# A change to a kernel

A Trainium2 kernel in Tile. Each change is traced through the code before it is run; then its result is given, and at the end why.

## The kernel

This version passes the check below.

~~~python
import math
from collections import defaultdict
from contextlib import ExitStack
from functools import partial
import concourse.bass as bass
import concourse.tile as tile
from concourse import mybir
from concourse.bass import ts
from concourse.masks import make_identity
from concourse._compat import with_exitstack
F32 = mybir.dt.float32
U32 = mybir.dt.uint32
I32 = mybir.dt.int32
AF = mybir.ActivationFunctionType
ALU = mybir.AluOpType
AX = mybir.AxisListType
PSUM = bass.MemoryType.PSUM
P = 128
THETA = 10000.0
SCALE_BASE = 64
NEG = -1.0e30
HIGHEST = 3.0e38
@with_exitstack
def kernel_body(
    ctx: ExitStack,
    tc: tile.TileContext,
    x: bass.AP,
    w_q: bass.AP,
    w_k: bass.AP,
    w_v: bass.AP,
    w_o: bass.AP,
    gate_w: bass.AP,
    w_gate_up: bass.AP,
    w_down: bass.AP,
    sh_gate_up: bass.AP,
    sh_down: bass.AP,
    rope: bass.AP,
    out: bass.AP,
):
    nc = tc.nc
    ET = mybir.EngineType
    B, S, D = x.shape
    HD = rope.shape[1]
    NH = w_q.shape[1] // HD
    NKV = w_k.shape[1] // HD
    GRP = NH // NKV
    E = gate_w.shape[0]
    I = w_down.shape[1]
    SI = sh_down.shape[0]
    K = 2
    assert HD == P and S % P == 0 and S <= 512 and D % P == 0
    NC = D // P
    NQ = S // P
    NT = B * NQ
    HQ = NQ // 2
    SCALE = 1.0 / math.sqrt(HD)
    NB = NT * K + E - 1
    NB0 = NT * K + E // 2
    IB = P // 2
    IA = I - IB
    assert IA <= P <= I and P == 2 * IB
    NS = -(-SI // P)
    SC = -(-SI // NS)
    xf = x.flatten_outer_dims().rearrange("(n p) d -> p n d", p=P)
    of = out.flatten_outer_dims().rearrange("(n p) d -> p n d", p=P)
    xs_d = tc.dram_tile([NB * P, D], F32, name="xs_d")
    ys_d = tc.dram_tile([NB * P, D], F32, name="ys_d")
    s_d = tc.dram_tile([(B - 1) * S, D], F32, name="s_d")
    sf_d = s_d.rearrange("(n p) d -> p n d", p=P)
    VH, EH = NKV * HD // 2, E // 2
    VW = VH + EH
    v_d = tc.dram_tile([(B - 1) * S, 2 * VW], F32, name="v_d")
    pt_d = [tc.dram_tile([P, NQ * (NQ + 1) // 2 * P], F32, name=f"pt_d{k}") for k in range(2)]
    vf_d = v_d.rearrange("(n p) (h v) -> p n h v", p=P, h=2)
    const = ctx.enter_context(tc.tile_pool(name="const", bufs=1))
    keep = ctx.enter_context(tc.tile_pool(name="keep", bufs=1))
    small = ctx.enter_context(tc.tile_pool(name="small", bufs=3))
    wat = ctx.enter_context(tc.tile_pool(name="wat", bufs=1))
    w2 = ctx.enter_context(tc.tile_pool(name="w2", bufs=2))
    ps_pr = ctx.enter_context(tc.tile_pool(name="ps_pr", bufs=2, space=PSUM))
    ps_sc = ctx.enter_context(tc.tile_pool(name="ps_sc", bufs=2, space=PSUM))
    ps_tr = ctx.enter_context(tc.tile_pool(name="ps_tr", bufs=2, space=PSUM))
    ps_o = ctx.enter_context(tc.tile_pool(name="ps_o", bufs=1, space=PSUM))
    ps_s = ctx.enter_context(tc.tile_pool(name="ps_s", bufs=1, space=PSUM))
    xn = keep.tile([P, NT, D], F32, name="xn")
    xnT = keep.tile([P, NC, NT * P], F32, name="xnT")
    s_sb = keep.tile([P, NQ, D], F32, name="s_sb")
    mv = keep.tile([P, NQ, 2], F32, name="mv")
    rstd = keep.tile([P, NT], F32, name="rstd")
    mean = keep.tile([P, NT], F32, name="mean")
    wts = keep.tile([P, K, NT], F32, name="wts")
    slot = keep.tile([P, K, NT], U32, name="slot")
    blk = keep.tile([1, NB + 1], I32, name="blk")
    hT_all = [keep.tile([P, 2, P], F32, name=f"hT{k}") for k in range(2)]
    wk = wat.tile([P, NC, NKV * HD], F32, name="wk")
    wq = wat.tile([P, NC, NH * HD], F32, name="wq")
    wo = wat.tile([P, NH, D], F32, name="wo")
    rp = wat.tile([P, 4, S], F32, name="rp")
    sgu = wat.tile([P, NC, 2 * SI], F32, name="sgu")
    sd = wat.tile([P, NS, D], F32, name="sd")
    rt_stack, fe_stack = ExitStack(), ExitStack()
    rt = rt_stack.enter_context(tc.tile_pool(name="rt", bufs=1))
    gw = rt.tile([E, D], F32, name="gw")
    wv = rt.tile([P, NC, 2, VW], F32, name="wv")
    def load_wq(q, engine=nc.sync):
        return engine.dma_start(
            wq[:, :, ts(q, GRP * HD)],
            w_q[:, ts(q, GRP * HD)].rearrange("(c p) n -> p c n", p=P),
        )
    def behind(first, *loads):
        for i in loads:
            tc.add_manual_dep(
                i.ins, first.ins.name,
                mybir.DependencyInfo(
                    mybir.DependencyClass.Sync, mybir.DependencyReason.SCHED_ONLY
                ),
                reason="pace",
            )
    for n in range(NQ):
        (nc.sync, nc.scalar)[n % 2].dma_start(xn[:, n, :], xf[:, n, :])
    nc.sync.dma_start(wk, w_k.rearrange("(c p) n -> p c n", p=P))
    load_wq(0)
    nc.sync.dma_start(rp[:, 2:], rope[2:].rearrange("k p s -> p k s"))
    nc.sync.dma_start(gw, gate_w)
    for k in range(2):
        nc.sync.dma_start(
            wv[:, :, k, :VH], w_v[:, ts(k, VH)].rearrange("(c p) n -> p c n", p=P)
        )
    nc.sync.dma_start(rp[:, :2], rope[:2].rearrange("k p s -> p k s"))
    nc.sync.dma_start(sgu, sh_gate_up.rearrange("(c p) j -> p c j", p=P))
    load_wq(1)
    for b in range(1, B):
        nc.sync.dma_start(xn[:, ts(b, NQ), :], xf[:, ts(b, NQ), :])
    def zeros(a, lo, hi):
        return nc.gpsimd.dma_start(
            a[lo * P : hi * P, :].rearrange("(b p) d -> p b d", p=P),
            zero.unsqueeze(1).to_broadcast([P, hi - lo, D]),
        )
    def load_wo(q):
        return nc.gpsimd.dma_start(
            wo[:, ts(q, GRP), :],
            w_o[ts(q, GRP * HD), :].rearrange("(h p) n -> p h n", p=P),
        )
    def load_last():
        for c in range(NS):
            m = min(SC, SI - c * SC)
            nc.gpsimd.dma_start(sd[:m, c, :], sh_down[c * SC : c * SC + m, :])
        return zeros(ys_d, NB0, NB)
    zero = const.tile([P, D], F32, name="zero")
    nc.gpsimd.memset(zero, 0.0)
    ident = const.tile([P, P], F32, name="ident")
    make_identity(nc, ident)
    mask = wat.tile([P, S], F32, name="mask")
    nc.gpsimd.memset(mask, 0.0)
    nc.gpsimd.affine_select(
        out=mask, in_=mask, compare_op=ALU.is_ge, fill=NEG,
        base=S - P, pattern=[[-1, S]], channel_multiplier=1,
    )
    QU = P // GRP
    mask4 = wat.tile([P, S], F32, name="mask4")
    nc.gpsimd.memset(mask4, 0.0)
    nc.gpsimd.affine_select(
        out=mask4[:QU], in_=mask4[:QU], compare_op=ALU.is_ge, fill=NEG,
        base=S - QU, pattern=[[-1, S]], channel_multiplier=1,
    )
    for h in range(1, GRP):
        nc.gpsimd.tensor_copy(mask4[ts(h, QU), S - QU :], mask4[:QU, S - QU :])
    eps_t = const.tile([P, 1], F32, name="eps_t")
    nc.gpsimd.memset(eps_t, 1e-5)
    for hT in hT_all:
        nc.gpsimd.memset(hT[:IB, 1, :], 0.0)
    iota_e = rt.tile([P, E], F32, name="iota_e")
    nc.gpsimd.iota(
        iota_e, pattern=[[1, E]], base=0, channel_multiplier=0,
        allow_small_or_imprecise_dtypes=True,
    )
    before = rt.tile([P, P], F32, name="before")
    nc.gpsimd.memset(before, 1.0)
    nc.gpsimd.affine_select(
        out=before, in_=before, compare_op=ALU.is_gt, fill=0.0,
        base=0, pattern=[[1, P]], channel_multiplier=-1,
    )
    ones = rt.tile([P, P], F32, name="ones")
    nc.gpsimd.memset(ones, 1.0)
    steps = rt.tile([P, NT], F32, name="steps")
    nc.gpsimd.iota(
        steps, pattern=[[P, NT]], base=0, channel_multiplier=0,
        allow_small_or_imprecise_dtypes=True,
    )
    iota_b = rt.tile([1, NB], F32, name="iota_b")
    nc.gpsimd.iota(
        iota_b, pattern=[[1, NB]], base=0, channel_multiplier=0,
        allow_small_or_imprecise_dtypes=True,
    )
    def norm_first():
        r = rstd[:, :NQ]
        nc.scalar.activation(r[:, 0:1], eps_t, AF.Sqrt)
        for n in range(NQ):
            st = small.tile([P, nc.vector.BN_STATS_DIM], F32, name="st")
            nc.vector.bn_stats(st, xn[:, n, :])
            nc.vector.bn_aggr(mv[:, n, :], st)
            if n % HQ == HQ - 1:
                h = slice(n + 1 - HQ, n + 1)
                nc.scalar.activation(r[:, h], mv[:, h, 1], AF.Sqrt, bias=eps_t)
        for n in range(NQ):
            if n % HQ == 0:
                nc.vector.reciprocal(r[:, n : n + HQ], r[:, n : n + HQ])
            nc.vector.tensor_scalar(
                xn[:, n, :], xn[:, n, :], mv[:, n, 0:1], rstd[:, n : n + 1],
                ALU.subtract, ALU.mult,
            )
    def stats_of(n):
        for f, a in ((AF.Copy, mean), (AF.Square, rstd)):
            junk = rt.tile([P, D], F32, name="junk")
            kw = dict(scale=-1.0 / D) if f == AF.Copy else dict(bias=mean[:, n : n + 1])
            nc.scalar.activation(junk, xn[:, n, :], f, accum_out=a[:, n : n + 1], **kw)
    def halved(a, t, w, total):
        while w > 1:
            w //= 2
            o = t[:, :, :w] if w > 1 else total.unsqueeze(2)
            nc.gpsimd.tensor_add(o, a[:, :, :w], a[:, :, w : 2 * w])
            a = t
    def stats_of_last():
        b = B - 1
        x, m = xn[:, ts(b, NQ), :], mean[:, ts(b, NQ)]
        t = rt.tile([P, NQ, D // 2], F32, name="halves")
        d = rt.tile([P, NQ, D], F32, name="differences")
        halved(x, t, D, m)
        nc.gpsimd.tensor_scalar_mul(m, m, -1.0 / D)
        for n in range(NQ):
            nc.gpsimd.tensor_scalar_add(d[:, n, :], x[:, n, :], m[:, n : n + 1])
        nc.gpsimd.tensor_mul(d, d, d)
        halved(d, t, D, rstd[:, ts(b, NQ)])
    def deviations():
        r = rstd[:, NQ:]
        nc.scalar.activation(r, r, AF.Sqrt, bias=eps_t, scale=1.0 / D)
    def norms():
        r, m = rstd[:, NQ:], mean[:, NQ:]
        nc.vector.reciprocal(r, r)
        nc.gpsimd.tensor_mul(m, m, r)
        for n in range(NQ, NT):
            nc.gpsimd.tensor_scalar(
                xn[:, n, :], xn[:, n, :], rstd[:, n : n + 1], mean[:, n : n + 1],
                ALU.mult, ALU.add,
            )
    def turn(b, c):
        tp = ps_tr.tile([P, S], F32, name="tp")
        for t in range(NQ):
            nc.tensor.transpose(tp[:, ts(t, P)], xn[:, b * NQ + t, ts(c, P)], ident)
        nc.scalar.copy(xnT[:, c, ts(b, S)], tp)
    def turn_first():
        tps = [ps_tr.tile([P, S], F32, name="tp") for _ in range(NC)]
        for t in range(NQ):
            for c in range(NC):
                nc.tensor.transpose(tps[c][:, ts(t, P)], xn[:, t, ts(c, P)], ident)
        for c in range(NC):
            copy = (nc.scalar.copy, nc.vector.tensor_copy)[c % 2]
            paced.append(copy(xnT[:, c, :S], tps[c]))
    upto = rt.tile([P, E, E], F32, name="upto")
    nc.gpsimd.memset(upto, 1.0)
    nc.gpsimd.affine_select(
        out=upto, in_=upto, compare_op=ALU.is_ge, fill=0.0,
        base=0, pattern=[[1, E], [-1, E]], channel_multiplier=0,
    )
    full = [P, NT, E]
    lg = rt.tile(full, F32, name="r_lg")
    top = rt.tile([P, NT], F32, name="r_top")
    tot = rt.tile([P, NT], F32, name="r_tot")
    m8 = rt.tile([P, NT, 8], F32, name="r_m8")
    i8 = rt.tile([P, NT, 8], U32, name="r_i8")
    idx = rt.tile([P, NT, 8], F32, name="r_idx")
    pick = [rt.tile(full, F32, name=f"r_p{k}") for k in range(K)]
    both = rt.tile(full, F32, name="junk")
    run = rt.tile(full, F32, name="r_run")
    pos = rt.tile(full, F32, name="r_pos")
    def router_weights():
        tp = ps_tr.tile([P, S], F32, name="tp")
        for c in range(NC):
            nc.tensor.transpose(tp[:, ts(c, E)], gw[:, ts(c, P)], ident[:E, :E])
        nc.scalar.copy(
            wv[:, :, :, VH:], tp[:, : NC * E].rearrange("p (c h e) -> p c h e", c=NC, h=2)
        )
    def route_exp(b):
        r, shape = ts(b, NQ), [P, NQ, E]
        nc.vector.tensor_reduce(top[:, r], lg[:, r, :], AX.X, ALU.max)
        nc.vector.tensor_tensor(
            lg[:, r, :], lg[:, r, :], top[:, r].unsqueeze(2).to_broadcast(shape), ALU.subtract
        )
        nc.scalar.activation(lg[:, r, :], lg[:, r, :], AF.Exp)
    def route_top(b, h):
        r, shape = ts(b, NQ), [P, NQ, E]
        if h == 0:
            nc.vector.tensor_reduce(tot[:, r], lg[:, r, :], AX.X, ALU.add)
            nc.vector.reciprocal(tot[:, r], tot[:, r])
            nc.vector.tensor_tensor(
                lg[:, r, :], lg[:, r, :], tot[:, r].unsqueeze(2).to_broadcast(shape), ALU.mult
            )
        for n in range(b * NQ + h * HQ, b * NQ + (h + 1) * HQ):
            nc.vector.max(m8[:, n, :], lg[:, n, :])
            nc.vector.max_index(i8[:, n, :], m8[:, n, :], lg[:, n, :])
    def route_pick(b):
        r, shape = ts(b, NQ), [P, NQ, E]
        nc.vector.tensor_copy(idx[:, r, :], i8[:, r, :])
        ie = iota_e.unsqueeze(1).to_broadcast(shape)
        for k in range(K):
            nc.vector.tensor_copy(wts[:, k, r], m8[:, r, k])
            nc.vector.tensor_tensor(
                pick[k][:, r, :], ie, idx[:, r, k : k + 1].to_broadcast(shape), ALU.is_equal
            )
        nc.vector.tensor_add(both[:, r, :], pick[0][:, r, :], pick[1][:, r, :])
        for n in range(b * NQ, (b + 1) * NQ):
            if n:
                nc.vector.tensor_add(run[:, n, :], run[:, n - 1, :], both[:, n, :])
            else:
                nc.vector.tensor_copy(run[:, n, :], both[:, n, :])
    def route_slots():
        nc.gpsimd.tensor_sub(pos, run, both)
        cn = ps_tr.tile([P, 2, E], F32, name="tp")
        nc.tensor.matmul(cn[:, 0, :], before, run[:, NT - 1, :], start=True, stop=True)
        nc.tensor.matmul(cn[:, 1, :], ones, run[:, NT - 1, :], start=True, stop=True)
        cnt = rt.tile([P, 2, E], F32, name="r_cnt")
        nc.scalar.copy(cnt, cn)
        yield
        sq = [P, E, NT]
        cmp = rt.tile(sq, F32, name="gw")
        nc.vector.tensor_tensor(
            cmp, cnt[:, 1, :].unsqueeze(2).to_broadcast(sq),
            steps.unsqueeze(1).to_broadcast(sq), ALU.is_gt,
        )
        nb = rt.tile([P, E], F32, name="r_nb")
        nc.vector.tensor_reduce(nb, cmp, AX.X, ALU.add)
        yield
        cum = rt.tile([P, E, E], F32, name="halves")
        nc.vector.tensor_tensor(
            cum, nb.unsqueeze(1).to_broadcast([P, E, E]), upto, ALU.mult
        )
        end = rt.tile([P, E], F32, name="r_end")
        nc.vector.tensor_reduce(end, cum, AX.X, ALU.add)
        yield
        base = rt.tile([P, E], F32, name="r_base")
        nc.vector.tensor_sub(base, end, nb)
        nc.vector.scalar_tensor_tensor(
            base, base, float(P), cnt[:, 0, :], ALU.mult, ALU.add
        )
        nc.gpsimd.tensor_tensor(pos, pos, base.unsqueeze(1).to_broadcast(full), ALU.add)
        for k in range(K):
            nc.gpsimd.tensor_mul(pick[k], pick[k], pos)
        yield
        sf = rt.tile([P, K, NT], F32, name="r_sf")
        for k in range(K):
            nc.vector.tensor_reduce(sf[:, k, :], pick[k], AX.X, ALU.add)
        nc.vector.tensor_copy(slot, sf)
        yield
        wide = [1, NB, E]
        le = rt.tile(wide, F32, name="differences")
        nc.vector.tensor_tensor(
            le, iota_b.unsqueeze(2).to_broadcast(wide),
            end[0:1, :].unsqueeze(1).to_broadcast(wide), ALU.is_ge,
        )
        yield
        ex = rt.tile([1, NB], F32, name="r_ex")
        nc.vector.tensor_reduce(ex, le, AX.X, ALU.add)
        nc.vector.tensor_scalar_min(ex, ex, float(E - 1))
        nc.vector.tensor_copy(blk[:, :NB], ex)
        nc.vector.tensor_copy(blk[:, NB:], end[0:1, E - 1 :])
    scattered, paced = [], []
    def scatter(n):
        for k in range(K):
            i = nc.gpsimd.indirect_dma_start(
                out=xs_d,
                out_offset=bass.IndirectOffsetOnAxis(ap=slot[:, k, n : n + 1], axis=0),
                in_=xn[:, n, :], in_offset=None,
            )
            behind(paced[-1], i)
            for j in scattered:
                tc.declare_no_dep(i.ins, j.ins, reason="no two pairs have the same slot")
            scattered.append(i)
    wg_t, wd_t, xsT_t, hT_t = {}, {}, {}, {}
    wd_rows = bass.AP(w_down.tensor, w_down.offset, [[I * D, E], [D, P], [(I - P) * D, 2], [1, D]])
    def silu_times(h, g, u):
        nc.scalar.activation(h, g, AF.Tanh, scale=0.5)
        nc.vector.scalar_tensor_tensor(h, h, 1.0, g, ALU.add, ALU.mult)
        nc.vector.scalar_tensor_tensor(h, h, 0.5, u, ALU.mult, ALU.mult)
    def block_xs(i, n):
        xs = fe.tile([P, 2, D], F32, name="xs", bufs=1)
        nc.sync.dma_start(xs[:, :n, :], xs_d[i * P : (i + n) * P, :].rearrange("(n p) d -> p n d", p=P))
        for k in range(n):
            xsT_t[i + k] = xs[:, k, :]
    def block_load(i, copy=nc.gpsimd.tensor_copy):
        e = nc.sync.value_load(blk[0:1, i : i + 1], min_val=0, max_val=E - 1)
        wg = fe.tile([P, NC, 2, I], F32, name="wg", bufs=3)
        nc.sync.dma_start(
            wg.rearrange("p c t j -> p (c t j)"),
            w_gate_up[bass.ds(e, 1)].rearrange("o (p c) j -> p (o c j)", c=NC),
        )
        wb = fe.tile([P, NC, 2 * IB], F32, name="wb", bufs=2)
        copy(
            wb.rearrange("p c (t j) -> p (c t) j", t=2),
            wg.rearrange("p c t j -> p (c t) j")[:, :, IA:],
        )
        wg_t[i] = wg, wb
        wd_t[i] = fe.tile([P, 2, D], F32, name="wd", bufs=4)
        nc.sync.dma_start(wd_t[i], wd_rows[bass.ds(e, 1)].rearrange("o p c d -> p (o c) d"))
    def block_tokens(i, n):
        tp = ps_tr.tile([P, S], F32, name="tp")
        xsT = fe.tile([P, 2, NC, P], F32, name="xsT")
        for k in range(n):
            xs = xsT_t[i + k]
            for c in range(NC):
                nc.tensor.transpose(tp[:, ts(k * NC + c, P)], xs[:, c::NC], ident)
            xsT_t[i + k] = xsT[:, k]
        nc.scalar.copy(
            xsT[:, :n].rearrange("p n c t -> p (n c t)"), tp[:, : n * NC * P]
        )
    def block_hidden(i, pool, name):
        xsT, (wg, wb) = xsT_t.pop(i), wg_t.pop(i)
        gu = pool.tile([P, 3, P], F32, name=name)
        for k, m in enumerate((IA, IA, P)):
            for c in range(NC):
                w = wg[:, c, k, :IA] if k < 2 else wb[:, c, :]
                nc.tensor.matmul(
                    gu[:m, k, :], w, xsT[:, c, :], start=(c == 0), stop=(c == NC - 1)
                )
        hT = hT_all[i % 2]
        silu_times(hT[:IA, 0, :], gu[:IA, 0, :], gu[:IA, 1, :])
        silu_times(hT[IB:, 1, :], gu[:IB, 2, :], gu[IB:, 2, :])
        hT_t[i] = hT
    def spare(i):
        if i % 2:
            return ps_s.tile([P, D], F32, name="s")
        return ps_tr.tile([P, D], F32, name="tp")
    ys_t = []
    def block_down(i, n):
        hT, wd = hT_t.pop(i), wd_t.pop(i)
        y = ps_tr.tile([P, D], F32, name="tp")
        for c, m in enumerate((IA, P)):
            nc.tensor.matmul(y, hT[:m, c, :], wd[:m, c, :], start=(c == 0), stop=(c == 1))
        if not ys_t:
            ys_t.append([fe.tile([P, 2, D], F32, name="ys", bufs=1), 0])
        ys, k = ys_t[0]
        nc.scalar.copy(ys[:, k, :], y)
        ys_t[0][1] = k + 1
        if k == n - 1:
            ys_t.pop()
            lo = i + 1 - n
            nc.sync.dma_start(
                ys_d[lo * P : (i + 1) * P, :].rearrange("(n p) d -> p n d", p=P),
                ys[:, :n, :],
            )
    def more_blocks():
        n = nc.values_load(
            blk[0:1, NB : NB + 1], engines=[ET.PE, ET.DVE, ET.Activation, ET.SP],
            min_val=0, max_val=NB,
        )
        with tc.If(n > NB0, label="more"):
            for i in range(NB0, NB):
                block_xs(i, 1)
                block_load(i, nc.scalar.copy)
                block_tokens(i, 1)
                block_hidden(i, *PR)
                block_down(i, 1)
    hsT_t = {}
    def shared_hidden(b, c):
        if c == 0:
            hsT_t[b] = w2.tile([P, NS, S], F32, name="hsT", bufs=1)
        m = min(SC, SI - c * SC)
        g, u = [ps_tr.tile([P, S], F32, name="tp") for _ in range(2)]
        for o, ps in ((0, g), (SI, u)):
            for d in range(NC):
                nc.tensor.matmul(
                    ps[:m], sgu[:, d, o + c * SC : o + c * SC + m], xnT[:, d, ts(b, S)],
                    start=(d == 0), stop=(d == NC - 1),
                )
        silu_times(hsT_t[b][:m, c, :], g[:m], u[:m])
    def shared_down(b, t):
        y = spare(t)
        for c in range(NS):
            m = min(SC, SI - c * SC)
            nc.tensor.matmul(
                y, hsT_t[b][:m, c, ts(t, P)], sd[:m, c, :],
                start=(c == 0), stop=(c == NS - 1),
            )
        nc.scalar.copy(xn[:, b * NQ + t, :], y)
    yk_t = {}
    def gather(n):
        for k in range(K):
            yk_t[n, k] = f2.tile([P, D], F32, name="yk", bufs=6)
            nc.gpsimd.indirect_dma_start(
                out=yk_t[n, k], out_offset=None, in_=ys_d,
                in_offset=bass.IndirectOffsetOnAxis(ap=slot[:, k, n : n + 1], axis=0),
            )
    def combine(n):
        for k in range(K):
            nc.vector.scalar_tensor_tensor(
                xn[:, n, :], yk_t.pop((n, k)), wts[:, k, n : n + 1], xn[:, n, :],
                ALU.mult, ALU.add,
            )
    gth_t, xr_t, sr_t = {}, {}, {}
    def half(b, h):
        return slice(b * NQ + h * HQ, b * NQ + (h + 1) * HQ)
    def gate_tanh(b, h):
        gth_t[b, h] = f2.tile([P, HQ, D], F32, name="gth", bufs=1)
        nc.scalar.activation(gth_t[b, h], xn[:, half(b, h), :], AF.Tanh, scale=0.5)
    def gate(b, h):
        g, t = xn[:, half(b, h), :], gth_t.pop((b, h))
        if b < B - 1:
            nc.gpsimd.tensor_scalar(t, t, 0.5, 0.5, ALU.mult, ALU.add)
            nc.gpsimd.tensor_mul(g, g, t)
        else:
            nc.vector.scalar_tensor_tensor(g, t, 1.0, g, ALU.add, ALU.mult)
    def reload(b, h):
        xr_t[b, h] = f2.tile([P, HQ, D], F32, name="xr", bufs=3)
        nc.gpsimd.dma_start(xr_t[b, h], xf[:, half(b, h), :])
        if b < B - 1:
            sr_t[b, h] = f2.tile([P, HQ, D], F32, name="sr", bufs=2)
            nc.gpsimd.dma_start(sr_t[b, h], sf_d[:, half(b, h), :])
    def finish(b, h):
        g = xn[:, half(b, h), :]
        nc.gpsimd.tensor_mul(g, g, sr_t.pop((b, h)))
        nc.gpsimd.tensor_add(g, g, xr_t.pop((b, h)))
        nc.gpsimd.dma_start(of[:, half(b, h), :], g)
    def finish_last(h):
        g, s = xn[:, half(B - 1, h), :], s_sb[:, ts(h, HQ), :]
        nc.vector.scalar_tensor_tensor(s, g, 0.5, s, ALU.mult, ALU.mult)
        nc.vector.tensor_add(s, s, xr_t.pop((B - 1, h)))
    G = B * NH
    PO, PS, TP, PR = (ps_o, "po"), (ps_s, "s"), (ps_tr, "tp"), (ps_pr, "pr")
    v_sb, kT, qT, prob, sums_t, oT = {}, {}, {}, {}, {}, {}
    AHEAD = 2
    def keys(g):
        return (g + AHEAD) % GRP == 0 and g + AHEAD < G
    def plain(g):
        return not keys(g) and (12 <= g < S1_0 + 1 or E1 + 2 * NS <= g < GT + 2)
    def value(b, t, *banks):
        n = b * NQ + t
        if b:
            v = rt.tile([P, 2, VW], F32, name="v_st", bufs=2)
        else:
            if t == 0:
                v_sb[b] = w2.tile([P, NQ, 2, VW], F32, name="v_sb", bufs=1)
            v = v_sb[b][:, t]
        for k, (pool, name) in enumerate(banks):
            pv = pool.tile([P, VW], F32, name=name)
            for c in range(NC):
                nc.tensor.matmul(
                    pv, xnT[:, c, ts(n, P)], wv[:, c, k, :], start=(c == 0), stop=(c == NC - 1)
                )
            nc.scalar.copy(v[:, k, :], pv)
        nc.gpsimd.tensor_copy(lg[:, n, :].rearrange("p (h e) -> p h e", h=2), v[:, :, VH:])
        if b:
            nc.gpsimd.dma_start(vf_d[:, n - NQ], v)
    def reload_values(b):
        pool = w2 if b < B - 1 else f2
        v_sb[b] = pool.tile([P, NQ, 2, VW], F32, name="v_sb", bufs=1)
        for t in range(NQ):
            nc.sync.dma_start(v_sb[b][:, t], vf_d[:, (b - 1) * NQ + t])
    def rotated(b, w, h, cs, sn, out):
        pr = ps_pr.tile([P, S], F32, name="pr")
        for c in range(NC):
            nc.tensor.matmul(
                pr, w[:, c, ts(h, HD)], xnT[:, c, ts(b, S)],
                start=(c == 0), stop=(c == NC - 1),
            )
            if c == NC - 1:
                hh = HD // 2
                t2 = w2.tile([P, S], F32, name="rot2")
                nc.scalar.copy(t2[:hh], pr[hh:])
                nc.scalar.copy(t2[hh:], pr[:hh])
            yield
        nc.vector.tensor_mul(t2, t2, rp[:, sn, :])
        yield
        nc.vector.tensor_mul(pr, pr, rp[:, cs, :])
        yield
        if len(out.shape) > 2:
            pr, t2 = [t.rearrange("p (b q) -> p b q", q=QU) for t in (pr, t2)]
        nc.vector.tensor_add(out, pr, t2)
        yield
    def project(g):
        b, h = divmod(g, NH)
        if h % GRP == 0:
            kT[b, h // GRP] = w2.tile([P, S], F32, name="kT")
            yield from rotated(b, wk, h // GRP, 2, 3, kT[b, h // GRP])
            qT[g // GRP] = w2.tile([P, GRP * S], F32, name="qT")
        j, q = g % GRP, qT[g // GRP]
        if g < G - GRP:
            q = q.rearrange("p (b h q) -> p b h q", h=GRP, q=QU)[:, :, j, :]
        else:
            q = q[:, ts(j, S)]
        yield from rotated(b, wq, h, 0, 1, q)
    off = [P * i * (i + 1) // 2 for i in range(NQ + 1)]
    GT = G - 3
    def slots_of(i):
        last = NQ - 1
        return [(range(i + 1), i, NQ - 1)] if i < last else [
            (range(last), last, NQ - 1), (range(last, NQ), 2 * NQ - 1, 1)
        ]
    place = {(j, i): a + k * d for i in range(NQ) for js, a, d in slots_of(i) for k, j in enumerate(js)}
    assert sorted(place.values()) == list(range(NQ * (NQ + 1) // 2))
    NP = len(place)
    QB = P // 32
    prob_t = [w2.tile([P, off[NQ]], F32, name=f"prob{k}", bufs=1) for k in range(2)]
    def no_probabilities():
        for pb in prob_t:
            behind(paced[-1], nc.gpsimd.memset(pb, 0.0))
    def width(g, i):
        return i * P + (g % GRP + 1) * QU if g < G - GRP else (i + 1) * P
    def score(g, i):
        b, h = divmod(g, NH)
        q, k = divmod(g, GRP)
        if i == 0:
            pb = prob_t[g % 2]
            if g == G - 1:
                pb = w2.tile([P, off[NQ]], F32, name="turned", bufs=2)
            elif GRP <= g < G - GRP and k < 2:
                for j in range(1, NQ + 1):
                    lo = off[j] - P + (k + 1) * QU
                    nc.gpsimd.memset(pb[:, lo : lo + 2 * QU], 0.0)
            mx = small.tile([P, NQ], F32, name="mx")
            prob[g] = (pb, mx)
        pb, mx = prob[g]
        w = width(g, i)
        pool, name = ps_sc, "sc"
        if plain(g + 2):
            pool, name = (TP, (ps_sc, "sc"), (ps_sc, "sc"), PR)[i]
        elif i == 0 and g < GT:
            pool, name = TP if plain(g + 1) else PO
        elif i == NQ - 1 and g < GT and not E0 < g + 2 < E1:
            pool, name = PS
        sc = pool.tile([P, S], F32, name=name)
        nc.tensor.matmul(
            sc[:, :w], qT[q][:, ts(i * GRP + k if g < G - GRP else k * NQ + i, P)],
            kT[b, h // GRP][:, :w], start=True, stop=True,
        )
        nc.vector.tensor_tensor_reduce(
            pb[:, off[i] : off[i] + w], sc[:, :w], (mask4 if g < G - GRP else mask)[:, S - w :],
            -SCALE, HIGHEST, ALU.add, ALU.min, mx[:, i : i + 1],
        )
    def exponents(g, i):
        pb, mx = prob[g]
        if i == 0:
            sums_t[g] = small.tile([P, NQ], F32, name="sums")
        pi = pb[:, off[i] : off[i] + width(g, i)]
        nc.scalar.activation(
            pi, pi, AF.Exp, bias=mx[:, i : i + 1], scale=-1.0,
            accum_out=sums_t[g][:, i : i + 1],
        )
    def inverted(g):
        pb, sums = prob[g][0], sums_t.pop(g)
        ri = small.tile([P, NQ], F32, name="ri")
        nc.vector.reciprocal(ri, sums)
        prob[g] = (pb, ri)
    def normalise(g, i):
        if g >= GT and i == 0:
            inverted(g)
        pb, ri = prob[g]
        pi = pb[:, off[i] : off[i] + width(g, i)]
        if g < GT or i == NQ - 1:
            nc.scalar.activation(pi, pi, AF.Copy, scale=ri[:, i : i + 1])
        else:
            nc.vector.tensor_scalar_mul(pi, pi, ri[:, i : i + 1])
    pT_t = {}
    def transposed(g, i):
        if i == 0:
            pT_t[g] = w2.tile([P, NP, P], F32, name="pT", bufs=2)
        pb = prob[g][0]
        tp = ps_tr.tile([P, S], F32, name="tp")
        for j in range(i + 1):
            nc.tensor.transpose(
                tp[:, ts(j, P)], pb[:, off[i] + j * P : off[i] + (j + 1) * P], ident
            )
        for js, a, d in slots_of(i):
            nc.scalar.copy(
                pT_t[g][:, a : a + d * (len(js) - 1) + 1 : d, :],
                tp[:, js[0] * P : (js[-1] + 1) * P].rearrange("p (j q) -> p j q", q=P),
            )
    bT_t = {}
    def turned(g, i):
        if g not in bT_t:
            bT_t[g] = w2.tile([P, QB, NP, 32], F32, name="turned", bufs=2)
        pb = prob[g][0]
        for js, a, d in slots_of(i):
            nc.vector.transpose(
                bT_t[g][:, :, a : a + d * (len(js) - 1) + 1 : d, :].rearrange("p m j q -> p j m q"),
                pb[:, off[i] + js[0] * P : off[i] + (js[-1] + 1) * P].rearrange(
                    "p (j m k) -> p j m k", m=QB, k=32
                ),
            )
    def sent(g):
        bT = bT_t.pop(g).rearrange("p m i q -> p m (i q)")
        d = pt_d[g % 2].rearrange("(m k) (a c) -> a k m c", k=32, a=QB)
        for a in range(QB):
            nc.sync.dma_start(d[a], bT[ts(a, 32)])
    def brought(g):
        pT_t[g] = w2.tile([P, QB, NP, 32], F32, name="pT", bufs=2)
        nc.sync.dma_start(pT_t[g].rearrange("p a i q -> p (a i q)"), pt_d[g % 2])
    def weigh(g):
        b, h = divmod(g, NH)
        pT = pT_t.pop(g)
        po = ps_o.tile([P, S], F32, name="po")
        k, lo = divmod(h // GRP * HD, VH)
        for j in range(NQ):
            a = place[j, j]
            n = a + NQ - j
            if g < GT:
                o = po.rearrange("p (a i q) -> p a i q", a=QB, q=32)[:, :, j:, :]
                r = pT[:, :, a:n, :]
            else:
                o, r = po[:, j * P :], pT[:, a:n, :]
            nc.tensor.matmul(
                o, v_sb[b][:, j, k, lo : lo + HD], r, start=(j == 0), stop=(j == NQ - 1)
            )
        q, k = divmod(g, GRP)
        if k == 0:
            oT[q] = w2.tile([P, GRP * S], F32, name="oT")
        if g < G - GRP:
            o = oT[q].rearrange("p (b k q) -> p b k q", k=GRP, q=QU)[:, :, k, :]
            po = po.rearrange("p (b q) -> p b q", q=QU)
        elif g < GT:
            o = oT[q][:, ts(k, S)].rearrange("p (i a q) -> p i a q", a=QB, q=32)
            po = po.rearrange("p (a i q) -> p i a q", a=QB, q=32)
        else:
            o = oT[q][:, ts(k, S)]
        paced.append(nc.scalar.copy(o, po))
    def output(q, t, pool=ps_s, name="s"):
        b, k = divmod(q, NKV)
        last = k == NKV - 1
        s = pool.tile([P, D], F32, name=name)
        for j in range(GRP):
            nc.tensor.matmul(
                s, oT[q][:, ts(j * NQ + t, P)], wo[:, k * GRP + j, :],
                start=(j == 0), stop=(j == GRP - 1),
            )
        a = s_sb[:, t, :]
        if k == 0:
            nc.vector.tensor_copy(a, s)
        else:
            nc.vector.tensor_add(a, a, s)
        if last:
            nc.gpsimd.dma_start(sf_d[:, b * NQ + t, :], a)
    end_t = {}
    def ending(j, t):
        h = NH - GRP + j
        if j == 0:
            pool, name = (PR, (ps_sc, "sc"))[t // HQ]
            end_t[t] = pool.tile([P, D], F32, name=name)
        nc.tensor.matmul(
            end_t[t], oT[G // GRP - 1][:, ts(j * NQ + t, P)], wo[:, h, :],
            start=(j == 0), stop=(j == GRP - 1),
        )
        if j == GRP - 1:
            n = (B - 1) * NQ + t
            o = xn[:, n, :]
            nc.vector.scalar_tensor_tensor(o, o, 0.5, end_t[t], ALU.mult, ALU.mult)
            nc.vector.tensor_add(o, o, s_sb[:, t, :])
            nc.sync.dma_start(of[:, n, :], o)
    def weigh_last():
        g = G - 1
        pT = pT_t.pop(g)
        pos_t = [pool.tile([P, S], F32, name=name) for pool, name in (PO, PS)]
        k, lo = divmod((NKV - 1) * HD, VH)
        o = oT[g // GRP][:, ts(GRP - 1, S)]
        for t in range(NQ + 1):
            if t < NQ:
                po = pos_t[t % 2]
                for j in range(t + 1):
                    nc.tensor.matmul(
                        po[:, ts(t, P)], v_sb[B - 1][:, j, k, lo : lo + HD], pT[:, place[j, t], :],
                        start=(j == 0), stop=(j == t),
                    )
                nc.scalar.copy(o[:, ts(t, P)], po[:, ts(t, P)])
            if t:
                ending(GRP - 1, t - 1)
    START, SCORED, TURNED, PROJECTED, WEIGHED, END = range(6)
    at = defaultdict(list)
    def put(step, place, f, *args):
        at[step, place].append((f, args))
    def fill(step, place):
        for f, args in at.pop((step, place), ()):
            f(*args)
    ROUTED = NH - 1
    S1_0 = ROUTED + NQ
    put(-2, TURNED, router_weights)
    put(-2, PROJECTED, value, 0, 0, PO, PS)
    put(-1, PROJECTED, value, 0, 1, TP, TP)
    put(-1, PROJECTED, value, 0, 2, PO, PS)
    put(1, TURNED, value, 0, 3, TP, TP)
    put(-1, START, no_probabilities)
    put(0, START, stats_of_last)
    for n, g in enumerate((0, 1, 1, 2, 2, 3, 3, 3)):
        put(g, END, stats_of, NQ + n)
    put(4, PROJECTED, norms)
    E0 = ROUTED + 1 + NT // 2
    E1 = E0 + 2 + (NB0 + 1) // 2
    for b in range(1, B):
        for c in range(NC):
            put(4 + b, (PROJECTED, WEIGHED)[c], turn, b, c)
        put(b * NH + 3 if b < B - 1 else E1, WEIGHED, reload_values, b)
    def behind_step(f, *args):
        behind(paced[-1], f(*args))
    NZ = 6
    for i, lo in enumerate(range(0, NB, NZ)):
        put(6 + i, START, behind_step, zeros, xs_d, lo, min(lo + NZ, NB))
    for g, f in (
        (6, partial(load_wo, 0)), (5, partial(load_wq, 2, nc.gpsimd)), (8, partial(load_wo, 1)), (7, partial(load_wq, 3, nc.gpsimd)),
        (10, partial(load_wo, 2)), (12, partial(load_wo, 3)), (14, load_last),
    ):
        put(g, START, behind_step, f)
    for b, g in enumerate((6, 8, 9, 11)):
        put(g, TURNED, route_exp, b)
        put(g + 1, TURNED, route_top, b, 0)
        put(g + 1, TURNED, route_top, b, 1)
        put(g + 2, TURNED, route_pick, b)
    router = route_slots()
    for g, p in (
        (13, END), (14, TURNED), (14, TURNED), (15, TURNED), (16, TURNED), (17, TURNED), (18, TURNED)
    ):
        put(g, p, next, router, None)
    for i, (g, p) in enumerate((
        (6, TURNED), (6, WEIGHED), (6, END), (7, TURNED), (7, WEIGHED), (7, END),
        (8, TURNED), (8, END), (9, TURNED), (9, END), (10, TURNED), (10, END),
    )):
        put(g, p, value, 1 + i // NQ, i % NQ, *((PS, PR) if p == WEIGHED else (TP, TP)))
    for n in range(NT):
        put(ROUTED + 1 + n // 2, TURNED, scatter, n)
    for i in range(NB0):
        g = E0 + 1 + i // 2
        if i % 2 == 0:
            put(g - 1, START, block_xs, i, 2)
            put(g - 1, WEIGHED, block_tokens, i, 2)
        if i % 2 == 0:
            put(g, TURNED, block_hidden, i, *PS)
        put(g + 1, SCORED, block_down, i, 2)
    assert NB0 % 2 == 0
    for i in range(NB0):
        put(E0 + i // 2, TURNED, block_load, i)
    for i in range(1, NB0, 2):
        g = E0 + 1 + i // 2
        put(g, WEIGHED, block_hidden, i, *(TP if keys(g) else PR))
    for b in range(B):
        S0 = (3, S1_0 + 1)[b] if b < B // 2 else E1 + NS * (b - B // 2)
        S1 = S1_0 + b * (NS + 1) if b < B // 2 else S0 + NS
        for c in range(NS):
            put(S0 + c, TURNED if b or c else PROJECTED, shared_hidden, b, c)
        for t in range(NQ):
            put(S1, SCORED, shared_down, b, t)
            g = E1 + 1 + (4 * (b * NQ + t)) // 5
            put(g - 2, END, gather, b * NQ + t)
            put(g, TURNED, combine, b * NQ + t)
            if t % HQ == HQ - 1:
                h = t // HQ
                put(g, WEIGHED, gate_tanh, b, h)
                put(g + 1, TURNED, gate, b, h)
                put(g, END, reload, b, h)
                if b < B - 1:
                    put(g + 2, WEIGHED, finish, b, h)
                else:
                    put(G + 1 + h, WEIGHED, finish_last, h)
    q = (G - 1) // GRP - 1
    two = [(ending, (j, t)) for t in range(NQ) for j in range(2)]
    third = [(ending, (2, t)) for t in range(NQ)]
    tail = [
        [[], [(output, (q, 0))]],
        [[(output, (q, 1))], [(output, (q, 2, *PR))]],
        [[(output, (q, 3))], two],
        [third[:HQ], third[HQ:]],
    ]
    assert len(tail) == GRP == NQ
    put(4, TURNED, deviations)
    with tc.manual_schedule(engines={ET.PE, ET.DVE, ET.Activation, ET.SP}):
        w = ps_sc.tile([P, S], F32, name="sc")
        def busy(n):
            for _ in range(n):
                nc.tensor.matmul(w[:, :D], zero[:, :P], zero, start=True, stop=True)
        busy(6)
        norm_first()
        turn_first()
        busy(1)
        for g in range(-AHEAD, G + GRP):
            a, n, w, q = g - 2, g - 3, g - 4, g - 2 * GRP
            if g == E0 - 1:
                for _ in router:
                    pass
                rt_stack.close()
                fe = fe_stack.enter_context(tc.tile_pool(name="fe", bufs=2))
            fill(g, START)
            pieces = project(g + AHEAD) if g + AHEAD < G else iter(())
            for _ in range(NC):
                next(pieces, None)
            if 0 <= n < GT:
                for i in reversed(range(NQ)):
                    turned(n, i)
                sent(n)
            for i in range(NQ):
                if 0 <= a < G:
                    score(a, i)
                if GT <= n < G:
                    normalise(n, i)
                if GT <= w < G:
                    transposed(w, i)
                if g >= G and i % HQ:
                    for f, args in tail[g - G][i // HQ]:
                        f(*args)
                if i and 0 <= a < G:
                    exponents(a, i - 1)
                if i == HQ - 1:
                    fill(g, SCORED)
            if 0 <= a < G:
                exponents(a, NQ - 1)
            fill(g, TURNED)
            if 0 <= n < GT:
                brought(n)
            for _ in range(3 if keys(g) else 1):
                next(pieces, None)
            if 0 <= a < GT:
                inverted(a)
            for _ in pieces:
                pass
            fill(g, PROJECTED)
            if plain(g) or g == GT + 2:
                output(q // GRP, q % GRP)
                for i in reversed(range(NQ if a < GT else 0)):
                    normalise(a, i)
            if g == E1 - 1:
                tc.mark_branch_hint_location("more", "LikelyTaken", engines=[ET.PE])
            if 0 <= w < G - 1:
                weigh(w)
            elif w == G - 1:
                weigh_last()
            fill(g, WEIGHED)
            if 0 <= a < GT and not plain(g):
                for i in reversed(range(NQ)):
                    normalise(a, i)
            if g == E1 - 1:
                more_blocks()
                fe_stack.close()
                f2 = ctx.enter_context(tc.tile_pool(name="f2", bufs=2))
            if 0 <= q and g < G and not plain(g) and g != GT + 2:
                output(q // GRP, q % GRP)
            fill(g, END)
        assert not at
_INS = [
    "L0_attn_x", "L0_attn_Wq", "L0_attn_Wk", "L0_attn_Wv", "L0_attn_Wo",
    "L0_ffn_gate_w", "L0_ffn_w_gate_up", "L0_ffn_w_down",
    "L0_ffn_shared_gate_up", "L0_ffn_shared_down",
]
def _rope_tables(seq, head_dim):
    import numpy as np
    f = np.float32
    half = head_dim // 2
    inv_freq = f(1.0) / (f(THETA) ** (np.arange(half, dtype=f) / f(half)))
    pos = np.arange(seq, dtype=f)
    freqs = np.outer(pos, inv_freq).astype(f)
    freqs = np.concatenate([freqs, freqs], axis=-1)
    cos, sin = np.cos(freqs), np.sin(freqs)
    sin[:, :half] *= -1
    s = (pos + f(SCALE_BASE / 2.0)) / f(SCALE_BASE)
    s = np.broadcast_to(s[:, None], (seq, half))
    xs = np.stack([s, f(1.0) / s], axis=-1).reshape(seq, head_dim)
    kx = f(1.0) / xs
    tables = np.stack([cos * xs, sin * xs, cos * kx, sin * kx])
    return np.ascontiguousarray(tables.transpose(0, 2, 1)).astype(f)
def kernel(**inputs):
    import numpy as _np
    import concourse.bacc as _bacc
    import concourse.tile as _tile
    from concourse import mybir as _mybir
    from concourse.bass_utils import run_bass_kernel_spmd as _run
    nc = _bacc.Bacc("TRN2", target_bir_lowering=False, num_devices=1)
    arrays, args = {}, []
    def given(name, a):
        arrays[name] = a
        args.append(
            nc.dram_tensor(name, a.shape, _mybir.dt.from_np(a.dtype), kind="ExternalInput").ap()
        )
    for name in _INS:
        given(f"in_{name}_dram", _np.ascontiguousarray(inputs[name]))
    shape = inputs["L0_attn_x"].shape
    given("rope_dram", _rope_tables(shape[1], P))
    args.append(nc.dram_tensor("out_0_dram", shape, F32, kind="ExternalOutput").ap())
    with _tile.TileContext(nc) as tc:
        kernel_body(tc, *args)
    r = _run(nc, [arrays], core_ids=[0])
    return r.results[0]["out_0_dram"]
~~~

## The check

Each version is built for the chip and then run in the instruction-level simulator with its race detector on. The run must end, and the outputs must be finite and agree with the reference within bounds. A version can fail by a data race, a semaphore race, a deadlock, NaN or inf, wrong values, a read of memory that it has not written, or a refusal by the build. The simulator fills memory that was never written with NaN and refuses most reads of bytes that still belong to an earlier tile. Tile gives a tile its slot at its first write; tiles of one tag take their slots in the order in which the code first writes them, while other ready work may be reordered; a deadlock over slots is found when the kernel is built.

## Change 1, to the kernel above

~~~diff
--- before.py
+++ after.py
@@ -809,10 +809,11 @@
         put(g, TURNED, route_exp, b)
         put(g + 1, TURNED, route_top, b, 0)
         put(g + 1, TURNED, route_top, b, 1)
-        put(g + 2, TURNED, route_pick, b)
+        put(g + 2, PROJECTED, route_pick, b)
     router = route_slots()
     for g, p in (
-        (13, END), (14, TURNED), (14, TURNED), (15, TURNED), (16, TURNED), (17, TURNED), (18, TURNED)
+        (13, END), (14, PROJECTED), (14, PROJECTED), (15, PROJECTED), (16, TURNED),
+        (17, PROJECTED), (18, PROJECTED)
     ):
         put(g, p, next, router, None)
     for i, (g, p) in enumerate((
@@ -845,11 +846,11 @@
             put(S1, SCORED, shared_down, b, t)
             g = E1 + 1 + (4 * (b * NQ + t)) // 5
             put(g - 2, END, gather, b * NQ + t)
-            put(g, TURNED, combine, b * NQ + t)
+            put(g, PROJECTED, combine, b * NQ + t)
             if t % HQ == HQ - 1:
                 h = t // HQ
                 put(g, WEIGHED, gate_tanh, b, h)
-                put(g + 1, TURNED, gate, b, h)
+                put(g + 1, PROJECTED, gate, b, h)
                 put(g, END, reload, b, h)
                 if b < B - 1:
                     put(g + 2, WEIGHED, finish, b, h)
~~~

### Trace

1. The hunks.
   - Hunk 1a moves `route_pick(b)` from TURNED to PROJECTED of step g+2. It touches `idx`, `wts`, `pick`, `both` (tag `junk`) and `run`.
   - Hunk 1b moves router pieces at 14, 14, 15, 17 and 18 to PROJECTED; 13 END and 16 TURNED stay. It writes `cmp` (tag `gw`), `nb`, `cum` (tag `halves`), `end`, `base`, `pos`, `pick`, `le` (tag `differences`), `ex` and `blk`.
   - Hunk 2a moves `combine` to PROJECTED. It touches `yk` (6 slots), `wts` and `xn`.
   - Hunk 2b moves `gate` to PROJECTED of g+1. It touches `gth` (1 slot) and `xn`.
   - No shape, bank or operand changes.

2. Sizes. Four entries feed `route_exp`, so B=4. `len(tail) == GRP == NQ` gives 4. The pair `(PROJECTED, WEIGHED)[c]` gives NC=2. `load_wo(0..3)` gives NH=16. Hence G=64, NT=16, ROUTED=15, S1_0=19 and E0=24.
   The loop body runs fill TURNED, `brought`, the remaining `pieces` with `inverted`, fill PROJECTED, `output`/`normalise` when plain, `weigh`, fill WEIGHED, then fill END. Each move goes past `brought`, rotary work and the sum reciprocal. Those touch `pT`, `rot2`, `pr`, `qT`, `kT` and `ri`, none written or read by the moved functions.

3. Does `route_pick` still meet its producers and consumers? The steps for b=0..3 are 8, 10, 11, 13. `route_top` sits at 7, 9, 10, 12 TURNED, always earlier. The chain `run[:, n - 1, :]` needs b in order, and 8<10<11<13 keeps it. The first consumer is `route_slots` at (13, END), after (13, PROJECTED). Its matmul reads `run[:, NT - 1, :]` and its Pool subtract reads `both`, both already written.

4. Does the generator stay in order? It has six yields, so seven pieces: counts, `nb`, `end`, `base`/`pos`, `slot`, `le`, `blk`. The places are 13 END, 14 P, 14 P, 15 P, 16 T, 17 P, 18 P, which is monotone. The kept 16 TURNED matters: `scatter(0)` and `scatter(1)` are also at (16, TURNED), and the router put precedes them in the list, so `slot` is written first. Moving that piece too would have reversed them, but it is not moved.

5. Reused tags in `rt`. `gw` is last read by `router_weights` at -2; `cmp` is written at 14. `halves` and `differences` are traced at step 0 and complete before `norms` uses the statistics at 4; `cum` and `le` follow at 14 and 17. The `junk` tiles of `stats_of` end at 3, and `both` is first written at 8. `rt_stack.close()` comes at E0-1=23, after the last router piece at 18. `blk` is first loaded at step 24 by `block_load`. All closed.

6. `combine` steps relative to E1+1 for n=0..15 are 0,0,1,2,3,4,4,5,6,7,8,8,9,10,11,12. Its `gather` is two steps earlier at END. At END of step s, combines of s are already traced under either place. Live rows belong to s+1 and s+2, at most three, giving 3*2=6 `yk` tiles against six slots. The peak is unchanged because END follows PROJECTED.

7. Is `combine` ahead of its reader? `gate_tanh` for a half is at the same g as its second combine, in WEIGHED, after PROJECTED. `shared_down` writes `xn` in an earlier step's SCORED: for b=3 that is E1+2*NS, before E1+10 for the small NS this layout implies, and delaying `combine` cannot invert it.

8. Can the single `gth` slot cross? `gate_tanh` falls at E1+1,3,5,6,8,9,11,13 and `gate` one step later. The tight cases are E1+6 and E1+9: the old half's `gate` is in PROJECTED, the new half's `gate_tanh` in WEIGHED. The old read is traced first, and the dictionary keys differ. `finish` at g+2 WEIGHED still follows `gate` at g+1. The last gate, at E1+14, precedes `finish_last(1)` at G+2=66 while E1 stays near 50 or lower.

9. Could the in-order engines form a cycle? PE, DVE, Activation and SP follow one traced order, and each moved read still follows its writer. The Pool additions to `pos` wait on `base` at 15; nothing on DVE before that piece waits on them. Their result is needed only at 16. Tile records these dependencies itself, and the manual no-dependency pairs concern only scatters, with unchanged slots.

10. Every key is visited, since `fill(g, PROJECTED)` runs unconditionally, so `assert not at` holds. The riskiest access is the `gth` slot reuse at E1+6, closed by PROJECTED preceding WEIGHED. The arithmetic is identical. The forecast is a pass.

Verdict before the run: it passes the check (chance of passing: 95 in 100).

### Result

The version passed the check.

## Why change 1 passed

A near version read memory that it had not written, or went out of bounds:

~~~text
RuntimeError: Attempt to read data for sbuf tensor slot_100 (id: 13) accessed memory that's uninitialized
~~~

From that version to this one:

~~~diff
--- before.py
+++ after.py
@@ -813,5 +813,5 @@
     router = route_slots()
     for g, p in (
-        (13, END), (14, PROJECTED), (14, PROJECTED), (15, PROJECTED), (16, PROJECTED),
+        (13, END), (14, PROJECTED), (14, PROJECTED), (15, PROJECTED), (16, TURNED),
         (17, PROJECTED), (18, PROJECTED)
     ):
~~~

Hunk 1 could most easily have broken at the router's fifth piece. `route_slots` has six yields, so seven pieces, placed at 13 END, 14, 14 and 15 PROJECTED, 16 TURNED, then 17 and 18 PROJECTED. The fifth contains `nc.vector.tensor_copy(slot, sf)`.

`scatter(0)` and `scatter(1)` sit at `ROUTED+1+n//2` = 16, TURNED, and read `slot[:, k, n : n + 1]` as offsets. `fill` runs a place's list in the order of the puts, and the router's `put` comes before the scatter's. So `(16, TURNED)` emits the write first.

The near version had `(16, PROJECTED)` there. The body calls `fill(g, TURNED)` before `fill(g, PROJECTED)`, so both scatters were traced before any write of `slot`. No read-after-write dependency on that later write could then arise. Its message, a read of `slot_100` that is "uninitialized", fits the tile named `slot`. The reading instruction is not named, so the scatter is the likely reader.

The rule comes from the code's order of calls together with Tile's tracking of accesses in traced order. The other moved pieces have later readers. In hunk 2, `combine` still precedes `gate_tanh` at WEIGHED, and `gate` precedes the next `gate_tanh` that needs the single `gth` slot.

On a chip. No chip run of this version is shown, and a pass in the simulator leaves that open.

The trace in hindsight. The forecast was right. Step 4 decided it: it counted seven pieces, placed the `slot` write at 16 TURNED ahead of `scatter(0)` and `scatter(1)`, and said that moving that piece would reverse them. The near version's message bears this out. The six `yk` tiles and the `gth` handovers at E1+6 and E1+9 recount correctly.



Step 7 assumed a small `NS`, and step 8 assumed E1 "near 50 or lower"; `SI` and `E` are not printed. The pass settles both doubts for the simulator.

To carry over. When pieces of a generator move to a later place within a step, check each piece's outputs against readers filed at the old place of that same step, since a read-after-write dependency is recorded only if the write is traced first.
